# A change to a kernel

A Trainium2 kernel in raw Bass. Each change is traced through the code before it is run; then its result is given, and at the end why.

## The inputs

The reference program's inputs, by name, type and shape:

~~~text
x: float32 [6250, 128]
src: int32 [206250]
dst: int32 [206250]
edge_attr_2: float32 [206250, 2]
edge_type_50: int32 [206250]
L0_gnn_W: float32 [128, 256]
L0_gnn_b: float32 [128]
L1_gnn_W_src: float32 [128, 128]
L1_gnn_att_src: float32 [1, 4, 32]
L1_gnn_att_dst: float32 [1, 4, 32]
L1_gnn_W_res: float32 [128, 128]
L1_gnn_bias: float32 [128]
L1_gnn_gamma: float32 [128]
L1_gnn_beta: float32 [128]
L2_gnn_bases: float32 [4, 128, 128]
L2_gnn_comps: float32 [50, 4]
L2_gnn_alpha: float32 [50, 1]
L3_gnn_W1: float32 [258, 128]
L3_gnn_b1: float32 [128]
L3_gnn_gamma: float32 [128]
L3_gnn_beta: float32 [128]
L3_gnn_W2: float32 [128, 128]
L3_gnn_b2: float32 [128]
~~~

## The kernel

This version passes the check below. Parts that the changes do not touch are left out, as marked.

~~~python
from contextlib import ExitStack
import concourse.bass as bass
from concourse import mybir
ALU = mybir.AluOpType
ACT = mybir.ActivationFunctionType
AX_X = mybir.AxisListType.X
F32 = mybir.dt.float32
I32 = mybir.dt.int32
U16 = mybir.dt.uint16
BF16 = mybir.dt.bfloat16
ds = bass.ds
P = 128
TILE_SHIFT = 7
PAIR_SHIFT = 8
FEAT = 128
HEADS = 4
CH = FEAT // HEADS
PAIR = 2
GROUP = 4
# ... lines 20 to 23 left out
ABSENT = 1e30
SMALL = 1e-20
def gnn_program(nc, x, src, dst, edge_attr, edge_type, L0_W, L0_b, L1_W_src, L1_att_src, L1_att_dst,
# ... lines 27 to 31 left out
    BUCKETS = TILES + 1
# ... lines 33 to 42 left out
    MAPC = -(-PAIRS // P)
    GROUPS = CHUNKS // GROUP
    NAT_GROUPS = COLS // GROUP
    assert COLS % GROUP == 0 and FULL == P - 1
    RELS, BASES = L2_comps.shape
    DREC = 2
# ... lines 49 to 52 left out
    XROW = FEAT + 1 + DREC
    DUMPS = RING * GROUP * P
    ROW = FEAT + HEADS
    SCORES = 3 * HEADS
# ... lines 57 to 67 left out
    with ExitStack() as ctx:
        def sb(name, shape, dt=F32):
            return ctx.enter_context(nc.sbuf_tensor(name, shape, dt))[:]
        sem_names = []
        def sem(name):
            sem_names.append(name)
            return ctx.enter_context(nc.semaphore(name))
        NAT = (5 + KEYS + NREC) * COLS
        LAYERS = BUCKETS * FEAT * (1 + BASES)
        FILL_CHUNKS = 60
        region = sb("region", [P, max(NAT + FILL_CHUNKS * XROW, LAYERS)])
# ... lines 79 to 85 left out
        X = region[:, 0:at].rearrange("p (t f) -> p t f", f=FEAT)
# ... lines 87 to 93 left out
        rel_late = region[:, BUCKETS * FEAT:late]
        rel_ahead = region[:, late:LAYERS]
        comps_t = region[:, LAYERS:LAYERS + BASES * RELS].rearrange("p (b r) -> p b r", b=BASES)
        rows8 = region[:, at:at + WAVE * GROUP * ROW].rearrange("p (r u k) -> p r u k", r=WAVE, u=GROUP)[:, :, :, 0:XROW]
        kind_at = at + WAVE * GROUP * ROW
        kind_hot = region[:, kind_at:kind_at + GROUP * RELS].rearrange("p (u r) -> p u r", u=GROUP)
        kind_at += GROUP * RELS
        kind_coef = region[:, kind_at:kind_at + GROUP * BASES * RELS].rearrange("p (u b r) -> p u b r", u=GROUP, b=BASES)
        squares = region[:, at:at + TILES * FEAT].rearrange("p (t f) -> p t f", f=FEAT)
        Pt_flat = region[:, at:at + BUCKETS * FEAT]
        Pt = Pt_flat.rearrange("p (t f) -> p t f", f=FEAT)
        at += BUCKETS * FEAT
# ... lines 106 to 111 stand in the diff
        wide = sb("wide", [P, RING, GROUP, P])
        sq = sb("sq", [P, 2, GROUP, P])
        stD = sb("staged_dst", [P, RING, GROUP, DREC])
        stS = sb("staged_src", [P, RING, GROUP, SREC])
        stN = sb("staged_nat", [P, RING, GROUP, NREC])
# ... lines 117 to 119 left out
        coefs = sb("coefs", [P, 2, GROUP, BASES])
# ... lines 121 to 128 left out
        mapD = sb("map_dst", [1, P * MAPC], U16)
        mapS = sb("map_src", [1, P * MAPC], U16)
        iota16 = sb("iota16", [P, P], BF16)
        ident16 = sb("ident16", [P, P], BF16)
        iota = sb("iota", [P, P])
        diff = sb("diff", [P, P])
        ident = sb("ident", [P, P])
# ... lines 136 to 143 left out
        comps = sb("comps", [P, RELS, BASES])
        alpha = sb("alpha", [P, RELS])
# ... lines 146 to 148 left out
        col = sb("col", [P, BUCKETS])
        col2 = sb("col2", [P, BUCKETS])
        root = sb("root", [P, P])
        att = sb("att", [P, BUCKETS, SCORES])
        selfw = sb("selfw", [P, BUCKETS, HEADS])
# ... lines 154 to 160 stand in the diff
        attcol = sb("attcol", [P, 2])
        W0 = sb("W0", [P, 2, FEAT])
        W_src = sb("W_src", [P, FEAT + SCORES])
        W_res = sb("W_res", [P, FEAT])
        bases = sb("bases", [P, BASES, FEAT])
# ... lines 166 to 182 left out
        banks = [ctx.enter_context(nc.psum_tensor(f"bank{i}", [P, 512], F32))[:] for i in range(8)]
        padS = hot.rearrange("p q u n -> p (q u n)")
# ... lines 185 to 191 left out
        WAVE_ROUNDS = [-(-(GROUPS - r) // WAVE) for r in range(WAVE)]
        hot16 = hot.rearrange("p q u n -> p (q u n)").bitcast(BF16)[:, 0:RING * GROUP * P].rearrange(
            "p (q u n) -> p q u n", q=RING, u=GROUP)
        key_hot = hotT.rearrange("p q u n -> p (q u n)").bitcast(BF16)[:, 0:RING * KEYS * GROUP * BUCKETS].rearrange(
            "p (q k u t) -> p q k u t", q=RING, k=KEYS, u=GROUP)
# ... lines 197 to 202 stand in the diff
        def pair_out(q, j, width):
            return banks[q % 2][:, j * ROW:j * ROW + width]
        s_const = sem("const_ready")
        s_setup = sem("setup_steps")
        s_keys = sem("keys_loaded")
# ... lines 208 to 242 left out
        presets = []
        class Pass:
# ... lines 245 to 265 left out
            def gathered(self, i):
                return i * (16 * GROUP) + (16 * GROUP + self.gathered0)
        s_node = {what: sem(f"nodes_{what}") for what in ("start", "fetched", "turned", "copied", "product", "taken")}
# ... lines 269 to 275 left out
        def when(i, q, more=0):
            return 4 * i + (q + more)
# ... lines 278 to 282 left out
        def pipeline(eng, stages, groups=GROUPS, ring=RING):
            stages = [(*stage, groups)[:3] for stage in stages]
            ahead = max(lead for _, lead, _ in stages)
            last = (groups - ahead) // ring
            def step(i, q, within=groups):
                for f, lead, n in stages:
                    g = q + lead
                    if not isinstance(i, int):
                        if n >= within:
                            f(i + g // ring if g >= ring else i, g % ring)
                    elif 0 <= ring * i + g < n:
                        f((ring * i + g) // ring, g % ring)
            def loop(i0, i1, within):
                with eng.Fori(i0, i1) as i:
                    for q in range(ring):
                        step(i, q, within)
            for s in range(-ahead, ring):
                step(s // ring, s % ring)
            short = min(n for _, _, n in stages)
            if short < groups:
                until = min((n - lead) // ring for _, lead, n in stages if n == short)
                loop(1, until, short)
                for q in range(ring):
                    step(until, q)
                loop(until + 1, last, groups)
            else:
                loop(1, last, groups)
            for s in range(last * ring, groups):
                step(s // ring, s % ring)
        s_staged = [sem(f"records_staged{q}") for q in range(RING)]
        s_gathered = [sem(f"rows_gathered{q}") for q in range(RING)]
        p0 = Pass("l0", "hot turned hotT summed", None, gathers=False)
        p0b = Pass("l0b", "hot summed", p0, loads=0, gathers=False)
        p1a = Pass("l1a", "hot turned hotT spread weighted", p0b)
        p1b = Pass("l1b", "hot turned hotT spread used weighted scaled summed", p1a, loads=1, gathers=False)
        p2 = Pass("l2", "hot scaled used", p1b)
        p3a = Pass("l3a", "hot turned hotT summed", p2)
        p3b = Pass("l3b", "hot weighted summed", p3a, gathers=False)
        s_payload = sem("l0_payload_copied")
        s_rows = sem("l0_rows_ready")
        s_rscat = [sem(f"l0_rows_scattered{q}") for q in range(RING)]
        s_degsum = sem("l0_degrees_summed")
        s_degadd = sem("l0_degrees_added")
# ... lines 326 to 331 stand in the diff
        s_recT = sem("l3a_records_turned")
        s_recTc = sem("l3a_records_copied")
        s_square = sem("l3a_squares")
        s_sqsum = sem("l3a_squares_summed")
# ... lines 336 to 340 left out
        s_col_out = sem("l3b_scale_turned")
        for s in s_hstored + s_rows_stored:
            presets.append((s, 16))
        for ps in (p0b, p1b, p3a, p3b):
# ... lines 345 to 350 stand in the diff
                    (p1a.weighted, 2 * PAIRS_OF_GROUP), (s_max, PAIRS_OF_GROUP * RING),
                    (p1b.spread, 2), (p1b.used, 2), (s_exp, 2), (s_last_base, RING),
                    (p2.used, 2 * GROUP), (p2.scaled, GROUP * RING), (s_square, RING), (s_sqsum, 2)]
        n0 = NodeLoop(None, sources=2)
        n1a = NodeLoop(n0)
        n1b = NodeLoop(n1a)
        n2 = NodeLoop(n1b, sources=BASES, turn=False)
# ... lines 358 to 361 left out
        presets += [(s, 16) for s in s_cstored]
# ... lines 363 to 373 left out
        def _(sp):
            def load_by_partition(flat, width, to, done):
                body = flat[0:FULL * COLS * width].rearrange("(p n) -> p n", p=FULL)
                most = FULL // 16 * 16
                sp.dma_start(to[0:most], body[0:most]).then_inc(done, 16)
                sp.dma_start(to[most:FULL], body[most:FULL]).then_inc(done, 16)
                sp.dma_start(to[FULL:FULL + 1, 0:REST * width],
                             flat[FULL * COLS * width:].rearrange("(p n) -> p n", p=1)).then_inc(done, 16)
# ... lines 382 to 415 left out
            sp.dma_start(xp_table[PAD_NODE:NODES, FEAT:ROW], zeros[:, 0:HEADS]).then_inc(s_table0, 16)
            sp.wait_ge(s_fill, 16 * S_FILLS)
            sp.wait_ge(s_fields, 4)
            def stage_nat(i, q):
# ... lines 420 to 423 left out
                sp.dma_start(stN[:, q], natS[:, ds(16 * i + 4 * q, 4), :]).then_inc(s_nstage[q], 16)
# ... lines 425 to 431 left out
            def stage_records(ps, st, view, also=None):
                def stage(i, q):
                    if not (isinstance(i, int) and i == 0):
# ... lines 435 to 438 left out
                        else:
                            sp.wait_ge(ps.hot, when(i, q, -3))
                        if ps is p1a:
                            sp.wait_ge(s_rows_stored[q], 16 * i + 16)
                        elif ps is p2:
                            sp.wait_ge(s_gathered[q], i * (16 * GROUP) + ps.gathered0)
                    sp.dma_start(st[:, q], view[:, ds(16 * i + 4 * q, 4), :]).then_inc(s_staged[q], 16)
                pipeline(sp, [(stage, 0)] + ([(also, 0)] if also is not None else []))
            def load_rows(i, q):
                sp.wait_ge(p1b.summed, when(i, q, 1))
                sp.dma_start(G[:, q], xp_edges[:, ds(16 * i + 4 * q, 4), :]).then_inc(s_rows_loaded[q], 16)
# ... lines 450 to 452 left out
            def load_x_rows(i, r):
                if not (isinstance(i, int) and i == 0):
                    sp.wait_ge(p0b.summed, wave(i, r, RING + 1 - WAVE))
                sp.dma_start(rows8[:, r], rows_view[:, ds(32 * i + 4 * r, 4), :]).then_inc(s_wave[r], 16)
# ... lines 457 to 460 left out
            sp.dma_start(table[:, :, FEAT:ROW], att[:, 0:TILES, 2 * HEADS:SCORES]).then_inc(s_stored, 16)
# ... lines 462 to 466 left out
            for q in range(RING):
                sp.wait_ge(s_gathered[q], p1a.gathered1)
# ... lines 469 to 491 left out
            def load_hidden(i, r):
# ... lines 493 to 497 left out
                if not (isinstance(i, int) and i == 0):
                    sp.wait_ge(p3b.summed, wave(i, r, RING + 1 - WAVE))
                sp.dma_start(hid(r), hidden[:, ds(32 * i + 4 * r, 4), :]).then_inc(s_wave[r], 16)
# ... lines 501 to 506 left out
        def _(pool):
# ... lines 508 to 529 left out
            def scatter_rows(i, q):
                pool.wait_ge(s_payload, when(i, q, 1))
                pool.wait_ge(s_rows, when(i, q, 3))
# ... lines 533 to 539 left out
            def gather_rows(ps, st, table, width):
                def gather(i, q):
                    if ps is p1a:
                        pool.wait_ge(s_rows_stored[q], 16 * i + 16)
                        if not (isinstance(i, int) and i == 0):
                            pool.wait_ge(p1a.spread, 8 * i + (2 * q - 6))
# ... lines 546 to 549 left out
                    for u in range(GROUP):
                        pool.indirect_dma_start(out=G[:, q, u, 0:width], out_offset=None, in_=table,
                                                in_offset=offset(st[:, q, u, 0:1].bitcast(I32))
                                                ).then_inc(s_gathered[q], 16)
# ... lines 554 to 561 left out
            def gather_q(i, r):
# ... lines 563 to 567 left out
                for u in range(GROUP):
                    pool.indirect_dma_start(out=G[:, q, u, 0:FEAT], out_offset=None, in_=q_table,
                                            in_offset=offset(stM[:, h, q, u, 0:1].bitcast(I32))
                                            ).then_inc(s_gathered[q], 16)
            pipeline(pool, [(gather_q, 0)], ring=WAVE)
        @block.scalar
        def _(act):
# ... lines 575 to 582 left out
            for t in range(BUCKETS + 1):
                if t >= 2:
                    act.wait_ge(s_sign, t - 1)
                act.activation(sign_junk[:, t % 2], key_tiles[:, 1], ACT.Sign,
                               scale=2.0, bias=half_step[:, t:t + 1], accum_out=signs[:, t:t + 1]
                               ).then_inc(s_sign, 1)
            act.activation(natS[:, :, 0].bitcast(I32), key_d, ACT.Copy).then_inc(s_fields, 1)
            act.activation(natS[:, :, MOVED].bitcast(I32), key_s, ACT.Copy).then_inc(s_fields, 1)
            act.wait_ge(s_kinds, 96)
            act.activation(natS[:, :, KIND], kind, ACT.Copy).then_inc(s_fields, 1)
            act.activation(natS[:, :, ATTR:ATTR + 2], attr_in, ACT.Copy).then_inc(s_fields, 1)
# ... lines 594 to 607 left out
            act.dma_start(mapD, mapD_dram.rearrange("(a c) -> a c", a=1)).then_inc(s_maps, 16)
            act.dma_start(mapS, mapS_dram.rearrange("(a c) -> a c", a=1)).then_inc(s_maps, 16)
            act.wait_ge(s_w_tr, 1)
            act.activation(W0.rearrange("p k f -> p (k f)"), banks[0][:, 0:2 * FEAT], ACT.Copy).then_inc(s_w_copied, 1)
            act.activation(W_src[:, 0:FEAT], banks[0][:, 2 * FEAT:3 * FEAT], ACT.Copy).then_inc(s_w_copied, 1)
            act.activation(W_res, banks[0][:, 3 * FEAT:4 * FEAT], ACT.Copy).then_inc(s_w_copied, 1)
            act.wait_ge(s_w_tr, 2)
            act.activation(W_src[:, FEAT:FEAT + SCORES], banks[1][:, 0:SCORES], ACT.Copy).then_inc(s_w_copied, 1)
            def feed(nl, sources, turn=True):
                n = len(sources)
                def fetch(t2, r):
                    act.wait_ge(nl.turned if turn else nl.product, t2 * 2 + (r + 1 + (nl.turned0 if turn else nl.done0)))
                    for k, a in enumerate(sources):
                        act.activation(xs[:, r, k:k + 1, :], a[:, ds(t2 * 2 + r, 1), 0:FEAT], ACT.Copy
                                       ).then_inc(nl.fetched, 1)
                def bring_back(t2, r):
                    act.wait_ge(nl.turned, t2 * 2 + (r + 3 + nl.turned0))
                    act.wait_ge(nl.product, t2 * 2 + (r + 1 + nl.done0))
                    act.activation(xT[:, r, 0:n, :], banks[r][:, 0:n * P].rearrange("p (k f) -> p k f", k=n),
# ... lines 627 to 645 stand in the diff
                act.wait_ge(s_degsum, when(i, q, 1))
                act.activation(hotT[:, q % 2].rearrange("p u n -> p (u n)"), turned16[q % 2], ACT.Copy
                               ).then_inc(p0.hotT, 1)
            def take_rows(i, q):
                act.wait_ge(p0.summed, when(i, q, 3))
                if not (isinstance(i, int) and i == 0):
                    act.wait_ge(s_rscat[q], 64 * i)
                act.activation(G[:, q, :, 0:FEAT], banks[q % 2].rearrange("p (u f) -> p u f", u=GROUP), ACT.Copy
                               ).then_inc(s_rows, 1)
            def store_coefs(i, q):
                act.wait_ge(s_coef, 12 * i + (3 * q + 3))
                act.dma_start(recS_dram.rearrange("(p c) k -> p c k", p=P)[:, ds(16 * i + 4 * q, 4), SREC - BASES:SREC],
                              coefs[:, q % 2]).then_inc(s_cstored[q % 2], 16)
            pipeline(act, [(turn_back, 1), (take_rows, 0), (store_coefs, 0)])
            feed(n0, [X, acc])
# ... lines 661 to 676 stand in the diff
            take_root(BUCKETS)
            def scale_hot(i, q):
                act.wait_ge(p2.hot, when(i, q, 1))
                for u in range(GROUP):
                    act.wait_ge(p2.used, 16 * i + (4 * q + u + 5))
                    for b in range(BASES - 1):
                        ins = act.activation(wide[:, u, b, :], hot[:, q, u, :], ACT.Copy,
                                             scale=stS[:, q, u, 4 + b:5 + b])
                    ins.then_inc(p2.scaled, 1)
            pipeline(act, [(scale_hot, 0)])
            feed(n2, [rel_acc[:, :, b * P:(b + 1) * P] for b in range(BASES)], turn=False)
            take_root(TILES)
            feed(n3a, [X])
            def copy_hotT_records(i, r):
                act.wait_ge(p3a.turned, wave(i, r, 5))
                act.wait_ge(p3a.summed, wave(i, r, 3))
                act.activation(hotT[:, r % 2].rearrange("p u n -> p (u n)"), banks[4 + r % 2], ACT.Copy
                               ).then_inc(p3a.hotT, 1)
                if r % RING == 0:
                    h = r // RING
                    act.wait_ge(s_recT, 2 * i + (h + 1))
                    act.wait_ge(p3a.summed, wave(i, r, RING - WAVE + RING))
                    act.activation(recT[:, h], banks[6 + h][:, 0:P], ACT.Copy).then_inc(s_recTc, 1)
            def square(i, r):
                act.wait_ge(s_sqsum, wave(i, r, 1))
                act.wait_ge(p3a.added, 16 * i + (2 * r + 10))
                act.activation(sq[:, r % 2], wide[:, r % RING], ACT.Square).then_inc(s_square, 1)
                act.dma_start(hidden[:, ds(32 * i + 4 * r, 4), :], wide[:, r % RING]).then_inc(s_hstored[r % RING], 16)
# ... lines 705 to 709 left out
        def _(pe):
            def load_tiles(row, i, q):
                _, v = nc.values_load_multi_w_load_instructions(
                    row[0:1, ds(8 * i + 2 * q, 2)], engines=[mybir.EngineType.PE], min_val=0,
                    max_val=BUCKETS - 1, skip_runtime_bounds_check_because="the maps hold tiles")
                return v
# ... lines 716 to 722 left out
            def raise_totals(i, q):
                pe.wait_ge(s_key_hot, when(i, q, 1))
# ... lines 725 to 742 left out
            for k in range(4):
                ins = pe.transpose(banks[0][:, k * P:(k + 1) * P], raw[:, k, :], ident)
            ins.then_inc(s_w_tr, 1)
# ... lines 746 to 749 left out
            def scatter_hot(ps, width, ready=None):
                def f(i, q):
                    pe.wait_ge(ps.hot, when(i, q, 1))
                    pe.wait_ge(ps.added, 8 * i + (2 * q + 6))
                    if ready is None:
                        pe.wait_ge(s_gathered[q], ps.gathered(i))
                    else:
                        pe.wait_ge(ready, when(i, q, 1))
                    for u in range(GROUP):
                        ins = pe.matmul(pair_out(q, u // PAIR, width), hot[:, q, u, :], G[:, q, u, 0:width],
                                        start=(u % PAIR == 0), stop=(u % PAIR == PAIR - 1))
                    ins.then_inc(ps.summed, 1)
# ... lines 762 to 776 stand in the diff
                for u in range(GROUP):
                    ins = pe.transpose(turned16[q % 2][:, u * P:(u + 1) * P], hot16[:, q, u, :], ident16)
                ins.then_inc(p0.turned, 1)
            def expand_x(i, q):
                pe.wait_ge(p0.hotT, when(i, q, 3))
                pe.wait_ge(s_rows, when(i, q, 1))
                tiles = load_tiles(mapS, i, q)
                for u in range(GROUP):
                    ins = pe.matmul(banks[q % 2][:, u * P:(u + 1) * P], hotT[:, q % 2, u, :],
                                    X[:, ds(tiles[u // PAIR], 1), :], start=True, stop=True)
                ins.then_inc(p0.summed, 1)
            pe.wait_ge(s_x, 32)
            pipeline(pe, [(turn_src, 1), (expand_x, 0)])
            def sum_rows(i, r):
                q = r % RING
                pe.wait_ge(p0b.hot, wave(i, r, 1))
                pe.wait_ge(p0b.added, 16 * i + (2 * r + 6))
                for u in range(GROUP):
                    ins = pe.matmul(pair_out(q, u // PAIR, FEAT + 1), hot[:, q, u, :], rows8[:, r, u, 0:FEAT + 1],
                                    start=(u % PAIR == 0), stop=(u % PAIR == PAIR - 1))
                ins.then_inc(p0b.summed, 1)
            pipeline(pe, [(sum_rows, 0)], ring=WAVE)
            def node_loop(nl, n, product, turn=True):
                def turn_tile(t2, r):
                    pe.wait_ge(nl.fetched, t2 * (2 * n) + (n * r + n + nl.fetched0))
                    pe.wait_ge(nl.copied, t2 * 2 + (r + 1 + nl.turned0))
                    for k in range(n):
                        ins = pe.transpose(banks[r][:, k * P:(k + 1) * P], xs[:, r, k, :], ident)
                    ins.then_inc(nl.turned, 1)
# ... lines 806 to 820 left out
            def spread_scores(i, q):
                pe.wait_ge(s_gathered[q], p1a.gathered(i))
                for j in range(PAIRS_OF_GROUP):
                    pe.wait_ge(p1a.weighted, 8 * i + (2 * q + j + 3))
                    for h in range(HEADS):
                        for c in range(PAIR):
                            at_ = (h % 2) * PAIR_EDGES + c * P
                            score = G[:, q, PAIR * j + c, FEAT + h:FEAT + h + 1]
# ... lines 829 to 843 stand in the diff
            for k, a in enumerate((acc, squares)):
                pe.wait_ge(s_bn_in, k + 1)
                pe.matmul(banks[4][:, 0:FEAT], ones, a[:, 0, 0:FEAT], start=True, stop=False)
                with pe.Fori(1, TILES - 1) as t:
                    pe.matmul(banks[4][:, 0:FEAT], ones, a[:, ds(t, 1), 0:FEAT], start=False, stop=False)
                pe.matmul(banks[4][:, 0:FEAT], ones[0:LAST, :], a[0:LAST, TILES - 1, 0:FEAT],
                          start=False, stop=True).then_inc(s_bn_out, 1)
            def relation_sums(i, q):
                pe.wait_ge(s_gathered[q], p2.gathered(i))
                pe.wait_ge(s_last_base, when(i, q, 5))
                wide_bases = (BASES - 1) * P
                for u in range(GROUP):
                    first, final = u % PAIR == 0, u % PAIR == PAIR - 1
                    to = banks[2 * (q % 2) + u // PAIR]
                    pe.wait_ge(p2.scaled, 16 * i + (4 * q + u + 17))
                    if first:
                        pe.wait_ge(p2.added, 8 * i + (2 * q + u // PAIR + 5))
                    ins = pe.matmul(to[:, 0:wide_bases], G[:, q, u, 0:FEAT],
                                    wide[:, u, 0:BASES - 1].rearrange("p b n -> p (b n)"), start=first, stop=final)
                    if final:
                        for v in range(u - PAIR + 1, u + 1):
                            ins = pe.matmul(to[:, wide_bases:], G[:, q, v, 0:FEAT], sq[:, q % 2, v, :],
                                            start=(v == u - PAIR + 1), stop=(v == u))
                    ins.then_inc(p2.used, 1)
            pipeline(pe, [(relation_sums, 0)])
            def product2(to, r):
                for b in range(BASES):
                    ins = pe.matmul(to[:, 0:FEAT], xs[:, r, b, :], bases[:, b, :],
# ... lines 872 to 889 left out
            def turn_hot16(i, r):
                pe.wait_ge(p3a.hot, wave(i, r, 1))
                pe.wait_ge(p3a.hotT, wave(i, r, 1))
                for u in range(GROUP):
                    ins = pe.transpose(banks[4 + r % 2][:, u * P:(u + 1) * P], hot[:, r % RING, u, :], ident)
                ins.then_inc(p3a.turned, 1)
            def hidden_edges(i, r):
                h, q = r // RING, r % RING
                pe.wait_ge(p3a.hotT, wave(i, r, 3))
                pe.wait_ge(s_recTc, 2 * i + (h + 1))
                pe.wait_ge(p3a.added, 16 * i + (2 * r + 6))
                tiles = load_tiles(mapS, 2 * i + h, q)
                to = banks[r % 2]
                pe.matmul(to, recT[:, h], sel[:, q].rearrange("p u f -> p (u f)"), start=True, stop=False)
                for u in range(GROUP):
                    ins = pe.matmul(to[:, u * P:(u + 1) * P], hotT[:, r % 2, u, :],
                                    Pt[:, ds(tiles[u // PAIR], 1), :], start=False, stop=(u == GROUP - 1))
                ins.then_inc(p3a.summed, 1)
# ... lines 908 to 917 left out
            def scatter_hidden(i, r):
                q = r % RING
                pe.wait_ge(p3b.hot, wave(i, r, 1))
                pe.wait_ge(p3b.added, 16 * i + (2 * r + 6))
                pe.wait_ge(p3b.weighted, wave(i, r, 1))
                for u in range(GROUP):
                    ins = pe.matmul(pair_out(q, u // PAIR, FEAT), hot[:, q, u, :], hid(r)[:, u, :],
                                    start=(u % PAIR == 0), stop=(u % PAIR == PAIR - 1))
                ins.then_inc(p3b.summed, 1)
            pe.wait_ge(s_col_in, 1)
            pe.transpose(banks[4][:, 0:P], scale_row, ident).then_inc(s_col_out, 1)
# ... lines 929 to 931 left out
        def _(dve):
            steps = [0]
            def then(ins):
                steps[0] += 1
                ins.then_inc(s_step, 1)
                dve.wait_ge(s_step, steps[0])
            def load_tiles(row, i, q):
                _, v = nc.values_load_multi_w_load_instructions(
                    row[0:1, ds(8 * i + 2 * q, 2)], engines=[mybir.EngineType.DVE], min_val=0,
                    max_val=BUCKETS - 1, skip_runtime_bounds_check_because="the maps hold tiles")
                return v
# ... lines 943 to 946 left out
            dve.memset(region[:, 2 * COLS:5 * COLS], 0.0).then_inc(s_step, 1)
# ... lines 948 to 971 left out
            with dve.Fori(0, BUCKETS) as t:
                dve.wait_ge(s_cnt, t + 1)
                dve.tensor_scalar(wide.rearrange("p q u n -> p (q u n)")[:, 0:COLS], key_tiles[:, 0], iota[:, ds(t, 1)],
                                  0.0, ALU.is_equal, ALU.add, accum_out=cnt[:, ds(t, 1)]).then_inc(s_cnt, 1)
# ... lines 976 to 1053 left out
            for j in range(SCORES):
                h = j % HEADS
                part = slice(CH * h, CH * (h + 1))
# ... lines 1057 to 1069 left out
            def hot_of(ps, st, free):
                def f(i, q):
                    free(i, q)
                    dve.wait_ge(s_staged[q], ps.staged(i))
                    dve.tensor_tensor((hot16 if ps in (p0, p1a) else hot)[:, q], iota4,
                                      st[:, q, :, 1:2].to_broadcast([P, GROUP, P]), ALU.is_equal
                                      ).then_inc(ps.hot, 1)
                return f
            def free_when_summed(ps):
                return lambda i, q: dve.wait_ge(ps.summed, when(i, q, 1))
            def free_when_turned(ps):
                return lambda i, q: dve.wait_ge(ps.turned, when(i, q, 1))
            def add_sums(ps, row, width):
                def f(i, q):
                    tiles = load_tiles(row, i, q)
                    dve.wait_ge(ps.summed, when(i, q, 5))
                    for j in range(PAIRS_OF_GROUP):
                        dve.wait_ge(ps.added, 8 * i + (2 * q + j + 8))
                        to = acc[:, ds(tiles[j], 1), 0:width]
                        dve.tensor_tensor(to, to, pair_out(q, j, width).unsqueeze(1), ALU.add).then_inc(ps.added, 1)
                return f
# ... lines 1091 to 1096 left out
            def edge_coefs(i, q):
# ... lines 1098 to 1108 left out
                dve.tensor_reduce(coefs[:, q % 2], kind_coef, AX_X, ALU.add).then_inc(s_coef, 1)
            def add_degrees(i, q):
                tiles = load_tiles(mapS, i, q)
                dve.wait_ge(p0.hotT, when(i, q, 3))
                dve.tensor_reduce(deg_part[:, q % 2], hotT[:, q % 2].rearrange("p (j u) n -> p j (u n)", u=PAIR),
                                  AX_X, ALU.add).then_inc(s_degsum, 1)
                dve.wait_ge(s_degsum, when(i, q, 3))
# ... lines 1116 to 1123 left out
            def hot_of_rows(i, r):
                q = r % RING
                dve.wait_ge(p0b.summed, wave(i, r, 1))
                dve.wait_ge(s_wave[r], 16 * i + 16)
                dve.tensor_tensor(hot[:, q], iota4, rows8[:, r, :, XROW - 1:XROW].to_broadcast([P, GROUP, P]), ALU.is_equal
                                  ).then_inc(p0b.hot, 1)
            def add_rows(i, r):
                tiles = load_tiles(mapD, 2 * i + r // RING, r % RING)
                dve.wait_ge(p0b.summed, wave(i, r, 5))
# ... lines 1133 to 1160 left out
                def f(t2, r):
                    dve.wait_ge(nl.product, t2 * 2 + (r + 3 + nl.done0))
                    take(t2 * 2 + r, banks[2 + r])
# ... lines 1164 to 1177 left out
            then(dve.tensor_tensor(Xt, Xt, over_nodes(rows["b0"]), ALU.add))
            layer_norm()
            then(dve.memset(acc_flat, 0.0))
            def take1(t, bank):
                dve.tensor_scalar(acc[:, ds(t, 1), 0:FEAT], bank[:, 0:FEAT].unsqueeze(1), 0.0, None, ALU.add)
# ... lines 1183 to 1188 stand in the diff
                        dve.wait_ge(p1a.hotT, when(i, q, 3))
                    dve.wait_ge(p1a.spread, 8 * i + (2 * q + j + 1))
                    dve.sem_inc(s_seen, 1)
                    for h in range(HEADS):
                        at_ = (h % 2) * PAIR_EDGES
                        ins = dve.tensor_tensor_reduce(
                            out=wide[:, h, 2 * j:2 * j + 2, :], in0=banks[2 * j + h // 2][:, at_:at_ + PAIR_EDGES]
                            .rearrange("p (u n) -> p u n", u=PAIR), in1=hotT[:, q % 2, PAIR * j:PAIR * (j + 1), :],
                            scale=1.0, scalar=-ABSENT, op0=ALU.add, op1=ALU.max,
                            accum_out=chunk_max[:, q % 2, j, h:h + 1])
                    ins.then_inc(p1a.weighted, 1)
                return f
            tiles_now = {}
            def raise_max(j):
                def f(i, q):
                    if j == 0:
                        tiles_now[0] = load_tiles(mapD, i, q)
                    dve.wait_ge(p1a.weighted, 8 * i + (2 * q + j + 5))
                    dve.wait_ge(s_max, 8 * i + (2 * q + j + 8))
                    to = att[:, ds(tiles_now[0][j], 1), HEADS:2 * HEADS]
# ... lines 1209 to 1215 stand in the diff
            then(dve.scalar_tensor_tensor(out=a_max, in0=selfw, scalar=0.2, in1=selfw, op0=ALU.mult, op1=ALU.max))
            then(dve.tensor_tensor(selfw, a_dst, a_src, ALU.add))
            then(dve.scalar_tensor_tensor(out=selfw2, in0=selfw, scalar=0.2, in1=selfw, op0=ALU.mult, op1=ALU.max))
            then(dve.tensor_tensor(selfw, selfw2, a_max, ALU.subtract))
            dve.sem_inc(s_self, 1)
            dve.wait_ge(s_selfexp, 1)
            for h in range(HEADS):
# ... lines 1223 to 1241 stand in the diff
                r = G[:, q, :, 0:FEAT].rearrange("p u (h c) -> p u h c", h=HEADS)
                dve.tensor_tensor(r, r, G[:, q, :, FEAT:ROW].unsqueeze(3).to_broadcast([P, GROUP, HEADS, CH]),
                                  ALU.mult).then_inc(p1b.weighted, 1)
            pipeline(dve, [(weight_rows, 1), (hot_of(p1b, stD, free_when_summed(p1b)), 3),
                           (add_sums(p1b, mapD, ROW), 0), (edge_args, 2)])
            dve.wait_ge(p1b.added, 2 * GROUPS + 8)
            then(dve.tensor_scalar(selfw, acc[:, :, FEAT:ROW], 1e-16, None, ALU.add))
            then(dve.tensor_scalar(selfw[:, TILES:BUCKETS, :], selfw[:, TILES:BUCKETS, :], 1.0, None, ALU.max))
            then(dve.reciprocal(selfw2, selfw))
            for h in range(HEADS):
                then(dve.tensor_tensor(acc[:, 0:TILES, h * CH:(h + 1) * CH], acc[:, 0:TILES, h * CH:(h + 1) * CH],
                                       selfw2[:, 0:TILES, h:h + 1].to_broadcast([P, TILES, CH]), ALU.mult))
            node_loop(n1b, add_to(acc, n1b))
# ... lines 1255 to 1258 left out
            then(dve.tensor_tensor(acc_t, acc_t, over_nodes(mean_row), ALU.subtract))
# ... lines 1260 to 1280 left out
            def add_relations(i, q):
                tiles = load_tiles(mapS, i, q)
# ... lines 1283 to 1287 left out
            def scale_last(i, q):
                dve.wait_ge(p2.hot, when(i, q, 1))
# ... lines 1290 to 1292 left out
            def free_when_scaled(i, q):
                dve.wait_ge(p2.scaled, 16 * i + (4 * q + 4))
                dve.wait_ge(s_last_base, when(i, q, 1))
# ... lines 1296 to 1303 left out
            def take3(t, bank):
                dve.tensor_scalar(Pt[:, ds(t, 1), :], bank[:, 0:FEAT].unsqueeze(1), 0.0, None, ALU.add)
                dve.tensor_scalar(acc[:, ds(t, 1), 0:FEAT], bank[:, FEAT:2 * FEAT].unsqueeze(1), 0.0, None, ALU.add).then_inc(n3a.taken, 1)
# ... lines 1307 to 1323 left out
            def hot_of_round(ps, to, before, free):
                def f(i, r):
                    h, q = r // RING, r % RING
                    free(i, r)
                    if q == 0:
                        dve.wait_ge(s_round[h], 16 * i + (16 + 16 * before[h]))
                    dve.tensor_tensor(to[:, q], iota4, stM[:, h, q, :, 1:2].to_broadcast([P, GROUP, P]), ALU.is_equal
                                      ).then_inc(ps.hot, 1)
                return f
            def make_hidden(i, r):
                q = r % RING
                dve.wait_ge(p3a.summed, wave(i, r, 5))
                dve.wait_ge(s_gathered[q], (32 * GROUP) * i + (16 * GROUP * (r // RING + 1) + p3a.gathered0))
                dve.wait_ge(s_hstored[q], 32 * i + (16 * (r // RING) + 16))
                dve.wait_ge(s_square, wave(i, r, 1))
                dve.tensor_tensor(wide[:, q], banks[r % 2].rearrange("p (u n) -> p u n", u=GROUP),
                                  G[:, q, :, 0:FEAT], ALU.add).then_inc(p3a.added, PAIRS_OF_GROUP)
            pipeline(dve, [(hot_of_round(p3a, hot, (0, 0), lambda i, r: dve.wait_ge(p3a.turned, wave(i, r, 1))), 3),
# ... lines 1342 to 1356 left out
            def floor_hidden(i, r):
                dve.wait_ge(s_wave[r], 16 * i + (16 + 16 * WAVE_ROUNDS[r]))
                dve.tensor_tensor(hid(r), hid(r), over_nodes(floor_row, GROUP), ALU.max
                                  ).then_inc(p3b.weighted, 1)
            def add_hidden(i, r):
                tiles = load_tiles(mapS, 2 * i + r // RING, r % RING)
                dve.wait_ge(p3b.summed, wave(i, r, 5))
# ... lines 1364 to 1367 left out
            pipeline(dve, [(hot_of_round(p3b, hot, ROUNDS_OF, lambda i, r: dve.wait_ge(p3b.summed, wave(i, r, 1))), 3),
# ... lines 1369 to 1409 left out
~~~

## The check

Each version is built for the chip and then run in the instruction-level simulator with its race detector on. The run must end, and the outputs must be finite and agree with the reference within bounds. A version can fail by a data race, a semaphore race, a deadlock, NaN or inf, wrong values, a read of memory that it has not written, or a refusal by the build. The simulator fills memory that was never written with NaN and refuses most reads of bytes that still belong to an earlier tile.

## Change 1, to the kernel above

~~~diff
--- before.py
+++ after.py
@@ -106,6 +106,11 @@
         weighted_pq = region[:, at:at + TILES * FEAT].rearrange("p (t f) -> p t f", f=FEAT)
         at += TILES * FEAT
         weighted_q = region[:, at:at + TILES * FEAT].rearrange("p (t f) -> p t f", f=FEAT)
+        SPLIT = 3
+        PIECES = SPLIT * HEADS
+        att3_at = LAYERS + BASES * RELS
+        att3 = region[:, att3_at:att3_at + BUCKETS * PIECES].bitcast(BF16).rearrange(
+            "p (t s k h) -> p t s k h", s=2, k=SPLIT, h=HEADS)
         G = sb("gathered", [P, RING, GROUP, ROW])
         hot = sb("hot", [P, RING, GROUP, P])
         hotT = sb("hotT", [P, 2, GROUP, P])
@@ -154,7 +159,6 @@
         selfw2 = sb("selfw2", [P, BUCKETS, HEADS])
         chunk_max = sb("chunk_max", [P, 2, GROUP, HEADS])
         e_sum = sb("e_sum", [P, 2, GROUP, HEADS])
-        e_lrelu = sb("e_lrelu", [P, 2, GROUP, HEADS])
         e_arg = sb("e_arg", [P, 2, GROUP, HEADS])
         raw = sb("raw", [P, 4, FEAT])
         blockdiag = sb("blockdiag", [P, SCORES])
@@ -197,6 +201,10 @@
         key_pos = sq.rearrange("p q u n -> p q (u n)")[:, :, 0:KEYS * GROUP * BUCKETS].rearrange(
             "p q (k u t) -> p q k u t", k=KEYS, u=GROUP)
         running = banks[2][:, 0:KEYS * GROUP * BUCKETS].rearrange("p (k u t) -> p k u t", k=KEYS, u=GROUP)
+        plain16 = sq.rearrange("p q u n -> p (q u n)").bitcast(BF16)[:, 0:2 * GROUP * P].rearrange(
+            "p (q u n) -> p q u n", q=2, u=GROUP)
+        cast16 = wide.rearrange("p q u n -> p (q u n)").bitcast(BF16)[:, 0:2 * GROUP * P].rearrange(
+            "p (q u n) -> p q u n", q=2, u=GROUP)
         turned16 = [banks[4 + k].bitcast(BF16)[:, 0:GROUP * P] for k in range(2)]
         def hid(r):
             return wide[:, r] if r < RING else G[:, r - RING, :, 0:FEAT]
@@ -326,6 +334,10 @@
         s_rows_stored = [sem(f"l1a_rows_stored{q}") for q in range(RING)]
         s_rows_loaded = [sem(f"l1b_rows_loaded{q}") for q in range(RING)]
         s_max = sem("l1a_max_taken")
+        s_plain = sem("l1a_plain_turned")
+        s_score = sem("l1a_scores_of_edges")
+        s_edge = sem("l1a_edge_steps")
+        s_cast = sem("l1b_hot_cast")
         s_self = sem("l1_self_arg")
         s_selfexp = sem("l1_self_exp")
         s_exp = sem("l1b_exp")
@@ -345,6 +357,7 @@
             presets.append((ps.summed, RING))
         for ps in (p0, p1a, p3a):
             presets.append((ps.turned, RING))
+        presets += [(p1b.turned, 2), (s_plain, 2), (s_score, 2)]
         for ps in (p0, p1a, p1b, p3a):
             presets.append((ps.hotT, 2))
         presets += [(p0.summed, 2), (s_rows, 2), (s_degsum, 2), (s_key_done, RING), (s_degadd, PAIRS_OF_GROUP),
@@ -627,19 +640,24 @@
                                    ACT.Copy).then_inc(nl.copied, 1)
                 act.wait_ge(nl.start, nl.start0 + 1)
                 pipeline(act, [(fetch, 1)] + ([(bring_back, 0)] if turn else []), groups=TILES, ring=2)
-            def copy_hotT(ps, scale=1.0, bias=0.0):
-                def f(i, q):
-                    act.wait_ge(ps.turned, when(i, q, 1 if ps is p1b else 5))
-                    if ps is p1a:
-                        act.wait_ge(p1a.weighted, 8 * i + (2 * q + 2))
-                    elif ps is p1b:
-                        act.wait_ge(ps.spread, when(i, q, 1))
-                    else:
-                        act.wait_ge(ps.summed, when(i, q, 3))
-                    act.activation(hotT[:, q % 2].rearrange("p u n -> p (u n)"),
-                                   turned16[q % 2] if ps is p1a else banks[4 + q % 2], ACT.Copy,
-                                   scale=scale, bias=bias).then_inc(ps.hotT, 1)
-                return f
+            def plain_hotT(i, q):
+                act.wait_ge(p1a.turned, when(i, q, 5))
+                act.wait_ge(s_score, when(i, q, 1))
+                act.activation(plain16[:, q % 2].rearrange("p u n -> p (u n)"), turned16[q % 2], ACT.Copy
+                               ).then_inc(s_plain, 1)
+            def absent_hotT(i, q):
+                act.wait_ge(p1a.weighted, 8 * i + (2 * q + 2))
+                act.activation(hotT[:, q % 2].rearrange("p u n -> p (u n)"), turned16[q % 2], ACT.Copy,
+                               scale=ABSENT, bias=-ABSENT).then_inc(p1a.hotT, 1)
+            def cast_hot(i, q):
+                act.wait_ge(p1b.hot, when(i, q, 1))
+                act.wait_ge(p1b.turned, when(i, q, 1))
+                act.activation(cast16[:, q % 2], hot[:, q], ACT.Copy).then_inc(s_cast, 1)
+            def copy_hotT(i, q):
+                act.wait_ge(p1b.turned, when(i, q, 3))
+                act.wait_ge(p1b.spread, when(i, q, 1))
+                act.activation(plain16[:, q % 2].rearrange("p u n -> p (u n)"), turned16[q % 2], ACT.Copy
+                               ).then_inc(p1b.hotT, 1)
             def turn_back(i, q):
                 act.wait_ge(p0.turned, when(i, q, 5))
                 act.wait_ge(p0.summed, when(i, q, 1))
@@ -661,16 +679,16 @@
             take_root(TILES)
             feed(n1a, [X])
             def store_rows(i, q):
-                act.wait_ge(s_gathered[q], p1a.gathered(i))
+                act.wait_ge(s_edge, 12 * i + (3 * q + 3))
                 act.dma_start(xp_edges[:, ds(16 * i + 4 * q, 4), :], G[:, q]).then_inc(s_rows_stored[q], 16)
-            pipeline(act, [(store_rows, 1), (copy_hotT(p1a, ABSENT, -ABSENT), 2)])
+            pipeline(act, [(plain_hotT, 2), (absent_hotT, 2), (store_rows, 0)])
             act.wait_ge(s_self, 1)
             act.activation(selfw2, selfw, ACT.Exp).then_inc(s_selfexp, 1)
             def exponentials(i, q):
                 act.wait_ge(p1b.used, when(i, q, 3))
                 act.wait_ge(s_rows_loaded[q], 16 * i + 16)
                 act.activation(G[:, q, :, FEAT:ROW], e_arg[:, q % 2], ACT.Exp).then_inc(s_exp, 1)
-            pipeline(act, [(copy_hotT(p1b), 3), (exponentials, 2)])
+            pipeline(act, [(cast_hot, 4), (copy_hotT, 3), (exponentials, 2)])
             feed(n1b, [X])
             take_root(FEAT)
             take_root(TILES)
@@ -762,15 +780,20 @@
                 return f
             def turn_hot(ps):
                 def f(i, q):
-                    pe.wait_ge(ps.hot, when(i, q, 1))
+                    pe.wait_ge(ps.hot if ps is p1a else s_cast, when(i, q, 1))
                     pe.wait_ge(ps.hotT, when(i, q, 1))
                     for u in range(GROUP):
-                        if ps is p1a:
-                            ins = pe.transpose(turned16[q % 2][:, u * P:(u + 1) * P], hot16[:, q, u, :], ident16)
-                        else:
-                            ins = pe.transpose(banks[4 + q % 2][:, u * P:(u + 1) * P], hot[:, q, u, :], ident)
+                        ins = pe.transpose(turned16[q % 2][:, u * P:(u + 1) * P],
+                                           hot16[:, q, u, :] if ps is p1a else cast16[:, q % 2, u, :], ident16)
                     ins.then_inc(ps.turned, 1)
                 return f
+            def pick_pieces(i, q, side, done):
+                tiles = load_tiles(mapD, i, q)
+                for u in range(GROUP):
+                    ins = pe.matmul(banks[6 + q % 2][:, PIECES * u:PIECES * (u + 1)], plain16[:, q % 2, u, :],
+                                    att3[:, ds(tiles[u // PAIR], 1), side].rearrange("p t k h -> p (t k h)"),
+                                    start=True, stop=True)
+                ins.then_inc(done, 1)
             def turn_src(i, q):
                 pe.wait_ge(p0.hot, when(i, q, 1))
                 pe.wait_ge(p0.hotT, when(i, q, 1))
@@ -829,15 +852,16 @@
                             ins = pe.matmul(banks[2 * j + h // 2][:, at_:at_ + P], score.to_broadcast([P, P]),
                                             ident, start=True, stop=True)
                     ins.then_inc(p1a.spread, 1)
-            pipeline(pe, [(turn_hot(p1a), 2), (spread_scores, 0)])
+            def score_dst(i, q):
+                pe.wait_ge(s_plain, when(i, q, 3))
+                if not (isinstance(i, int) and i == 0 and q < 2):
+                    pe.wait_ge(s_edge, 12 * i + (3 * q - 5))
+                pick_pieces(i, q, 0, s_score)
+            pipeline(pe, [(turn_hot(p1a), 2), (score_dst, 0), (spread_scores, 0)])
             def score_edges(i, q):
                 pe.wait_ge(p1b.hotT, when(i, q, 3))
                 pe.wait_ge(p1b.used, when(i, q, 1))
-                tiles = load_tiles(mapD, i, q)
-                for u in range(GROUP):
-                    ins = pe.matmul(banks[6 + q % 2][:, 2 * HEADS * u:2 * HEADS * (u + 1)], hotT[:, q % 2, u, :],
-                                    att[:, ds(tiles[u // PAIR], 1), 0:2 * HEADS], start=True, stop=True)
-                ins.then_inc(p1b.spread, 1)
+                pick_pieces(i, q, 1, p1b.spread)
             pe.wait_ge(s_selfexp, 2)
             pipeline(pe, [(score_edges, 2), (turn_hot(p1b), 3), (scatter_hot(p1b, ROW, p1b.weighted), 1)])
             node_loop(n1b, 1, product_of(W_res, FEAT))
@@ -1183,6 +1207,25 @@
                 dve.tensor_scalar(att[:, ds(t, 1), :], bank[:, FEAT:FEAT + SCORES].unsqueeze(1), 0.0, None, ALU.add).then_inc(n1a.taken, 1)
             node_loop(n1a, take1)
             dve.sem_inc(s_tables, 1)
+            def split_scores(side, part):
+                rest = part
+                for k in range(SPLIT):
+                    piece = att3[:, :, side, k, :]
+                    then(dve.tensor_copy(piece, rest))
+                    if k < SPLIT - 1:
+                        then(dve.tensor_tensor(selfw2, rest, piece, ALU.subtract))
+                        rest = selfw2
+            split_scores(0, att[:, :, 0:HEADS])
+            def sum_pieces(q):
+                return banks[6 + q % 2][:, 0:GROUP * PIECES].rearrange("p (u k h) -> p u h k", u=GROUP, k=SPLIT)
+            def edge_scores(i, q):
+                dve.wait_ge(s_score, when(i, q, 3))
+                dve.tensor_reduce(e_sum[:, q % 2], sum_pieces(q), AX_X, ALU.add).then_inc(s_edge, 1)
+                dve.wait_ge(s_edge, 12 * i + (3 * q + 1))
+                dve.tensor_tensor(e_arg[:, q % 2], e_sum[:, q % 2], G[:, q, :, FEAT:ROW], ALU.add).then_inc(s_edge, 1)
+                dve.wait_ge(s_edge, 12 * i + (3 * q + 2))
+                dve.scalar_tensor_tensor(out=G[:, q, :, FEAT:ROW], in0=e_arg[:, q % 2], scalar=0.2, in1=e_arg[:, q % 2],
+                                         op0=ALU.mult, op1=ALU.max).then_inc(s_edge, 1)
             def max_of_pair(j):
                 def f(i, q):
                     if j == 0:
@@ -1209,7 +1252,7 @@
                     dve.tensor_tensor(to, to, chunk_max[:, q % 2, j:j + 1, :], ALU.max).then_inc(s_max, 1)
                 return f
             pipeline(dve, [(hot_of(p1a, stD, free_when_turned(p1a)), 4), (max_of_pair(0), 1), (raise_max(0), 0),
-                           (max_of_pair(1), 1), (raise_max(1), 0)])
+                           (max_of_pair(1), 1), (edge_scores, 1), (raise_max(1), 0)])
             dve.wait_ge(s_max, 2 * GROUPS + 8)
             a_dst, a_max, a_src = (att[:, :, k * HEADS:(k + 1) * HEADS] for k in range(3))
             then(dve.tensor_tensor(selfw, a_dst, a_max, ALU.add))
@@ -1223,19 +1266,15 @@
                 then(dve.tensor_tensor(acc[:, 0:TILES, h * CH:(h + 1) * CH], acc[:, 0:TILES, h * CH:(h + 1) * CH],
                                        selfw2[:, 0:TILES, h:h + 1].to_broadcast([P, TILES, CH]), ALU.mult))
             then(dve.tensor_copy(acc[:, :, FEAT:ROW], selfw2))
+            split_scores(1, a_max)
             dve.sem_inc(s_selfexp, 1)
             def edge_args(i, q):
                 dve.wait_ge(p1b.spread, when(i, q, 3))
                 dve.wait_ge(s_exp, when(i, q, 1))
                 dve.wait_ge(s_rows_loaded[q], 16 * i + 16)
-                sc = banks[6 + q % 2][:, 0:GROUP * 2 * HEADS].rearrange("p (u k) -> p u k", u=GROUP)
-                dve.tensor_tensor(e_sum[:, q % 2], G[:, q, :, FEAT:ROW],
-                                  sc[:, :, 0:HEADS], ALU.add).then_inc(p1b.scaled, 1)
-                dve.wait_ge(p1b.scaled, 8 * i + (2 * q + 1))
-                dve.scalar_tensor_tensor(out=e_lrelu[:, q % 2], in0=e_sum[:, q % 2], scalar=0.2,
-                                         in1=e_sum[:, q % 2], op0=ALU.mult, op1=ALU.max).then_inc(p1b.scaled, 1)
-                dve.wait_ge(p1b.scaled, 8 * i + (2 * q + 2))
-                dve.tensor_tensor(e_arg[:, q % 2], e_lrelu[:, q % 2], sc[:, :, HEADS:2 * HEADS], ALU.subtract
+                dve.tensor_reduce(e_sum[:, q % 2], sum_pieces(q), AX_X, ALU.add).then_inc(p1b.scaled, 1)
+                dve.wait_ge(p1b.scaled, when(i, q, 1))
+                dve.tensor_tensor(e_arg[:, q % 2], G[:, q, :, FEAT:ROW], e_sum[:, q % 2], ALU.subtract
                                   ).then_inc(p1b.used, 1)
             def weight_rows(i, q):
                 dve.wait_ge(s_exp, when(i, q, 3))
~~~

### Trace

1. Hunks in order.
- 106: adds `att3`, BF16 over `region` from word `LAYERS + BASES*RELS`, BUCKETS*12 words.
- 154: drops `e_lrelu`.
- 197: `plain16` over `sq`, `cast16` over `wide`, both BF16, two slots each.
- 326/345: semaphores `s_plain`, `s_score`, `s_edge`, `s_cast`; presets 2 for `p1b.turned`, `s_plain`, `s_score`.
- 627/661: ACT functions `plain_hotT`, `absent_hotT`, `cast_hot`, `copy_hotT`; `store_rows` now at lead 0 on `s_edge`; p1b pipeline `cast_hot` 4, `copy_hotT` 3, `exponentials` 2.
- 762: `turn_hot` waits on `s_cast` in p1b and writes `turned16` (banks 4/5); `pick_pieces` writes banks 6/7.
- 829: `score_dst` joins p1a; `score_edges` uses `pick_pieces`.
- 1183/1209: DVE `split_scores`, `sum_pieces`, `edge_scores` at lead 1.
- 1223: `split_scores(1, a_max)`; new `edge_args`.

2. Does `att3` have the right size? BUCKETS*PIECES = 12 words per bucket, which is 24 BF16 = 2*3*4. It begins just after `comps_t` and beyond `rel_ahead`. Whether `region` reaches that far depends on COLS and BUCKETS; the lines of COLS and TILES are left out. `region` does not grow, so no space sum is needed.

3. Are the new operands legal? `pick_pieces` pairs BF16 `plain16` with BF16 `att3` and writes fp32 PSUM, 48 columns of one bank; `start=True` clears bits only, and no group there accumulates. The transposes take BF16 into BF16 views with 128 columns, an even run on a 4-byte boundary. `tensor_reduce` reads one PSUM input and writes F32. `edge_args` takes two SBUF inputs. All of these are legal.

4. Who writes `att3` before its first read? `split_scores(0, ...)` runs after `node_loop(n1a, take1)`, and each step goes through `then`. It comes after `dve.sem_inc(s_tables, 1)`, so that semaphore does not cover it. PE reads side 0 in `score_dst(0)` after `s_plain` >= 3, which needs `turned(0)`, which needs `p1a.hot` >= 1, a DVE instruction issued after the completed split. That orders the read. Side 1 is completed before the `s_selfexp` increment on which PE waits at 2.

5. In p1a, does `edge_scores` overwrite scores that PE still reads? `spread_scores` reads `G[:, q, ..., FEAT + h]`; `edge_scores(g)` writes `FEAT:ROW`. DVE runs `max_of_pair(1)` for the same g just before, with `wait_ge(p1a.spread, 8 * i + (2 * q + j + 1))` = 2g+2, all spreads of g. This is closed, and the same wait covers the gather.

6. Bank and slot reuse in p1a. `score_dst(g)` waits `s_edge` >= 3g-5 = 3(g-2)+1, so the reduce of g-2 has left bank 6+q%2; for g=2 that is 1, for g=5 it is 10. `plain_hotT(g)` waits `s_score` >= g+1 with preset 2, so g-2 has been read out of `plain16`. `store_rows(g)` waits `s_edge` >= 3g+3, the last of three steps. `turned16` is freed by `p1a.hotT`, raised by the absent copy, which follows the plain copy on ACT's strict FIFO queue. All counts agree.

7. Can p1a lock? At step s:
- ACT runs plain(s+2), absent(s+2), store(s).
- PE runs turn(s+2), score(s), spread(s).
- DVE runs hot(s+4), max0(s+1), raise0(s), max1(s+1), edge(s+1), raise1(s).

plain(s+2) needs turned(s+2), which needs hot(s+2) from DVE step s-2. It also needs score(s), which needs plain(s) and edge(s-2). absent(s+2) needs weighted(s), from DVE step s-1. store(s) needs edge(s), from DVE step s-1. hot(s+4) needs a record stage that waits for store(s). No edge returns to a later step, so p1a proceeds.

8. The p1b pipelines. Each engine executes its stages in listed order within a step: `for f, lead, n in stages`. The lists are:
- ACT: `[(cast_hot, 4), (copy_hotT, 3), (exponentials, 2)]`
- PE: score_edges 2, turn_hot 3, scatter_hot 1
- DVE: `[(weight_rows, 1), (hot_of(p1b, ...), 3), (add_sums, 0), (edge_args, 2)]`

Does the lead of 4 for `cast_hot` outrun the lead of 3 for its producer? The first trips decide it.

9. ACT prologue:
- step -4: cast(0).
- step -3: cast(1), copy(0).
- step -2: cast(2), copy(1), exp(0).

DVE prologue:
- step -3: hot(0).
- step -2: hot(1), edge_args(0).
- step -1: weight(0), hot(2), add_sums none, edge_args(1).

In step -1, `step(-1, 3)` gives weight g = 3+1-4 = 0 and hot g = 3+3-4 = 2, both within range.

10. Following the values. hot(0) makes `p1b.hot` 1 and cast(0) passes. hot(1) makes it 2 and cast(1) passes. PE turns group 0 on `s_cast` >= 1, and copy(0) waits `p1b.turned` >= 3, which is preset 2 plus that one. score_edges(0) then raises `p1b.spread` to 3, and edge_args(0) finishes, raising `p1b.used` to 3. So exp(0) has its data ready, given the loaded rows.

11. ACT now stands at cast(2): `act.wait_ge(p1b.hot, when(i, q, 1))` asks for 3, and the value is 2. The third increment is hot(2), in DVE step -1, behind weight(0). weight(0) begins with `dve.wait_ge(s_exp, when(i, q, 3))`, which asks for 3. `s_exp` is preset to 2 and only exp(0) adds to it. exp(0) stands on ACT's stream behind cast(2). The chain is cast(2) → hot(2) → weight(0) → exp(0) → cast(2), a closed cycle.

12. Could a preset break the cycle? The printed presets give `p1b.hot` nothing. `scatter_hot` waits for the same `when(i, q, 1)` as the sign that group g is ready, which a preset would make false. The cycle also recurs in the steady state: ACT step s runs cast(s+4) before exp(s+2), while DVE step s+1 runs weight(s+2) before hot(s+4). Before the change ACT had no wait on `p1b.hot`; its copy at lead 3 depended on hot(s+3), in DVE step s, behind only weight(s+1), whose exponential lies in ACT step s-1.

13. Remaining places. `cast16` overlays `wide`, last written by the max step, and cast(0) follows `p1b.hot`, which comes after those DVE writes. `cast_hot` waits `p1b.turned` >= g+1, freeing slot g-2. The three BF16 pieces hold close to fp32 precision, so values look safe. No race was found ahead of the cycle.

14. Forecast: p1a should complete. Then ACT should stop at the third `cast_hot`, DVE at the first `weight_rows`, and PE and the loads behind them. The stop is certain on every schedule, since each wait sits in a fixed instruction stream. The unseen extent of `region` is the only weaker rival. The expected failure is a deadlock.

Verdict before the run: it deadlocks (chance of passing: 3 in 100).

### Result

The version deadlocked.

~~~text
DeadlockException: Deadlock detected!
simulate(): machine quiescent with 6 timeline(s) still parked — deadlock:
  Core 0: ACT waits for DVE, DVE waits for ACT.
  The program has branches, so an instruction said to be still to come may never run.
  Core 0: ACT is stuck at I-2367 (EventSemaphore, just before kernel.py:655): l1b_hot (Sem171) is 2 and must be >= 3. DVE I-9440 (TensorTensor, kernel.py:1098) would add 1, but comes 2 instructions after I-9437, where DVE is stuck; 9 more instructions would add to it.
  Core 0: DVE is stuck at I-9437 (TensorTensor, kernel.py:1282): l1b_exp (Sem216) is 2 and must be >= 3. ACT I-2374 (Activation, kernel.py:690) would add 1, but comes 5 instructions after I-2367, where ACT is stuck; 11 more instructions would add to it.
  Core 0: PL is stuck at I-1246 (EventSemaphore, just before kernel.py:564): records_staged0 (Sem151) is 3456 and must be >= 5152. SP I-454 (DMACopy, kernel.py:458) adds 16 on each pass of its loop, and SP is stuck in that loop at I-11860; 2 more instructions would add to it.
  Core 0: PE is stuck at I-4856 (EventSemaphore, just before kernel.py:730): l1b_hotT (Sem173) is 3 and must be >= 4. ACT I-2371 (Activation, kernel.py:659) would add 1, but comes 3 instructions after I-2367, where ACT is stuck; 10 more instructions would add to it.
  Core 0: SP is stuck at I-11860 (FusedRegOps, just before kernel.py:462): l1b_summed (Sem178) is 4 and must be >= 5. PE I-4894 (Matmult, kernel.py:777) would add 1, but comes 17 instructions after I-4856, where PE is stuck; 11 more instructions would add to it.
~~~

## Trying a fix

Step 11's cycle: ACT stands at `l1b_hot` 2, needing 3; DVE at `l1b_exp` 2, needing 3. `cast_hot` must ask only for a group whose hot follows an exponential already issued; lead 3, as with `copy_hotT`, supplies this and keeps the printed stage order.

~~~diff
--- before.py
+++ after.py
@@ -689,5 +689,5 @@
                 act.wait_ge(s_rows_loaded[q], 16 * i + 16)
                 act.activation(G[:, q, :, FEAT:ROW], e_arg[:, q % 2], ACT.Exp).then_inc(s_exp, 1)
-            pipeline(act, [(cast_hot, 4), (copy_hotT, 3), (exponentials, 2)])
+            pipeline(act, [(cast_hot, 3), (copy_hotT, 3), (exponentials, 2)])
             feed(n1b, [X])
             take_root(FEAT)
~~~

ACT step s now needs hot(s+3), behind weight(s+1), whose exponential lies in ACT step s-1. The copy needs turn(s+3), which needs only the cast just issued and older copies. Slot counts do not change with the lead. The remaining risk is a later fault that the deadlock hid: a left-out wait on `p1b.scaled`, an overlap of `att3` with the rest of `region`, or values out of bounds. Chance of passing: 85 in 100.

The patched version passed the check.

The pass confirms that lead 3 ends the cycle and that p1b's counts and values hold; the patched version was not run on a chip. This cures the fault and drops no wait. It gives up one group of look-ahead for the cast. The try's "needs only the cast just issued and older copies" is false: on PE's stream `turn_hot` of s+3 also stands behind `score_edges` of s+2 and `scatter_hot` of s.

## Why change 1 failed

The deciding rule comes from the code: each engine runs one instruction stream in order, and `step` issues stages as listed. Before the change `copy_hotT` led by 3, so the hot tile it depended on stood behind a weighting whose exponential ACT had issued one step earlier. A chip would hang too; the Trainium skill's page on debugging hangs lists unsatisfiable semaphore waits as a cause.

The trace in hindsight. The forecast was right, and steps 11 and 12 decided it. The failing run settles step 12's doubt about a hidden preset: `p1b.hot` held just the two increments of hot(0) and hot(1). It also bears out step 7's conclusion, since the run got through p1a, and step 14's stopping points for ACT and DVE. Step 7's reason, "No edge returns to a later step", is false as written: `max_of_pair` of s+1, in DVE step s, waits for `spread_scores` of s+1, in PE step s+1. What PE waits for on DVE and ACT up to that spread lies in their steps up to s-1, so no cycle follows. Step 2 rested on left-out lines for the extent of `region`; the patched version keeps that layout and passes.

To carry over. When a stage with a new wait is put into one engine's pipeline, write out each engine's prologue and one steady step in stage order. Check that the producer it waits for does not stand, directly or through other engines, behind a wait that only an instruction later in the new stage's own stream can meet.
